# Which product tiles of the CIN layers run as split f32r passes, and the vector engine's work order at the end of each step

A Trainium2 kernel in raw Bass, reviewed for correctness before it was run.

## The reference

~~~python
import numpy as np
import jax
import jax.numpy as jnp
def _softmax(x, axis=-1):
    return jax.nn.softmax(x, axis=axis)
def _gelu(x):
    return jax.nn.gelu(x, approximate=True)
def _silu(x):
    return jax.nn.silu(x)
def _sigmoid(x):
    return jax.nn.sigmoid(x)
def _layernorm(x, axis=-1, eps=1e-05):
    m = jnp.mean(x, axis=axis, keepdims=True)
    v = jnp.var(x, axis=axis, keepdims=True)
    return (x - m) / jnp.sqrt(v + eps)
def _scatter_add(tgt, idx, src, axis=0):
    return tgt.at[idx].add(src)
def _segment_sum(src, seg, n):
    return jax.ops.segment_sum(src, seg, n)
kernel_name = 'mk_dlrm_tower_d1_rec_r8_0567cd'
def setup_inputs(seed: int=0):
    np.random.seed(seed)
    _w = jnp.asarray
    def _rec_inputs():
        import jax
        import jax.numpy as jnp
        _tk = jax.random.key(seed)
        dense_ctx = jax.random.normal(jax.random.fold_in(_tk, 190), (2048, 16), jnp.float32)
        ids = jnp.stack([jax.random.randint(jax.random.fold_in(_tk, 200 + f), (2048,), 0, v, jnp.int32) for f, v in enumerate([125000, 1000, 1000, 12500, 1000, 1000, 1250, 1250, 1250, 125000, 12500, 125000, 12500, 12500, 1250, 1250, 1000, 125000, 125000, 12500, 1250, 1250, 1000, 1250, 125000, 125000, 12500, 1250, 1000, 1250, 1000, 1000])], axis=1)
        tbl_0 = 0.05 * jax.random.normal(jax.random.fold_in(_tk, 500 + 0), (125000, 32), jnp.float32)
        tbl_1 = 0.05 * jax.random.normal(jax.random.fold_in(_tk, 500 + 1), (1000, 32), jnp.float32)
        tbl_2 = 0.05 * jax.random.normal(jax.random.fold_in(_tk, 500 + 2), (1000, 32), jnp.float32)
        tbl_3 = 0.05 * jax.random.normal(jax.random.fold_in(_tk, 500 + 3), (12500, 32), jnp.float32)
        tbl_4 = 0.05 * jax.random.normal(jax.random.fold_in(_tk, 500 + 4), (1000, 32), jnp.float32)
        tbl_5 = 0.05 * jax.random.normal(jax.random.fold_in(_tk, 500 + 5), (1000, 32), jnp.float32)
        tbl_6 = 0.05 * jax.random.normal(jax.random.fold_in(_tk, 500 + 6), (1250, 32), jnp.float32)
        tbl_7 = 0.05 * jax.random.normal(jax.random.fold_in(_tk, 500 + 7), (1250, 32), jnp.float32)
        tbl_8 = 0.05 * jax.random.normal(jax.random.fold_in(_tk, 500 + 8), (1250, 32), jnp.float32)
        tbl_9 = 0.05 * jax.random.normal(jax.random.fold_in(_tk, 500 + 9), (125000, 32), jnp.float32)
        tbl_10 = 0.05 * jax.random.normal(jax.random.fold_in(_tk, 500 + 10), (12500, 32), jnp.float32)
        tbl_11 = 0.05 * jax.random.normal(jax.random.fold_in(_tk, 500 + 11), (125000, 32), jnp.float32)
        tbl_12 = 0.05 * jax.random.normal(jax.random.fold_in(_tk, 500 + 12), (12500, 32), jnp.float32)
        tbl_13 = 0.05 * jax.random.normal(jax.random.fold_in(_tk, 500 + 13), (12500, 32), jnp.float32)
        tbl_14 = 0.05 * jax.random.normal(jax.random.fold_in(_tk, 500 + 14), (1250, 32), jnp.float32)
        tbl_15 = 0.05 * jax.random.normal(jax.random.fold_in(_tk, 500 + 15), (1250, 32), jnp.float32)
        tbl_16 = 0.05 * jax.random.normal(jax.random.fold_in(_tk, 500 + 16), (1000, 32), jnp.float32)
        tbl_17 = 0.05 * jax.random.normal(jax.random.fold_in(_tk, 500 + 17), (125000, 32), jnp.float32)
        tbl_18 = 0.05 * jax.random.normal(jax.random.fold_in(_tk, 500 + 18), (125000, 32), jnp.float32)
        tbl_19 = 0.05 * jax.random.normal(jax.random.fold_in(_tk, 500 + 19), (12500, 32), jnp.float32)
        tbl_20 = 0.05 * jax.random.normal(jax.random.fold_in(_tk, 500 + 20), (1250, 32), jnp.float32)
        tbl_21 = 0.05 * jax.random.normal(jax.random.fold_in(_tk, 500 + 21), (1250, 32), jnp.float32)
        tbl_22 = 0.05 * jax.random.normal(jax.random.fold_in(_tk, 500 + 22), (1000, 32), jnp.float32)
        tbl_23 = 0.05 * jax.random.normal(jax.random.fold_in(_tk, 500 + 23), (1250, 32), jnp.float32)
        tbl_24 = 0.05 * jax.random.normal(jax.random.fold_in(_tk, 500 + 24), (125000, 32), jnp.float32)
        tbl_25 = 0.05 * jax.random.normal(jax.random.fold_in(_tk, 500 + 25), (125000, 32), jnp.float32)
        tbl_26 = 0.05 * jax.random.normal(jax.random.fold_in(_tk, 500 + 26), (12500, 32), jnp.float32)
        tbl_27 = 0.05 * jax.random.normal(jax.random.fold_in(_tk, 500 + 27), (1250, 32), jnp.float32)
        tbl_28 = 0.05 * jax.random.normal(jax.random.fold_in(_tk, 500 + 28), (1000, 32), jnp.float32)
        tbl_29 = 0.05 * jax.random.normal(jax.random.fold_in(_tk, 500 + 29), (1250, 32), jnp.float32)
        tbl_30 = 0.05 * jax.random.normal(jax.random.fold_in(_tk, 500 + 30), (1000, 32), jnp.float32)
        tbl_31 = 0.05 * jax.random.normal(jax.random.fold_in(_tk, 500 + 31), (1000, 32), jnp.float32)
        _rk = jax.random.fold_in(_tk, 7)
        W_top1 = 0.0830455 * jax.random.normal(jax.random.fold_in(_tk, 801), (145, 512), jnp.float32)
        W_top2 = 0.0441942 * jax.random.normal(jax.random.fold_in(_tk, 802), (512, 256), jnp.float32)
        W_top3 = 0.0625 * jax.random.normal(jax.random.fold_in(_tk, 803), (256, 1), jnp.float32)
        b_top1 = jnp.zeros((512,), jnp.float32)
        b_top2 = jnp.zeros((256,), jnp.float32)
        return (dense_ctx, ids, tbl_0, tbl_1, tbl_2, tbl_3, tbl_4, tbl_5, tbl_6, tbl_7, tbl_8, tbl_9, tbl_10, tbl_11, tbl_12, tbl_13, tbl_14, tbl_15, tbl_16, tbl_17, tbl_18, tbl_19, tbl_20, tbl_21, tbl_22, tbl_23, tbl_24, tbl_25, tbl_26, tbl_27, tbl_28, tbl_29, tbl_30, tbl_31, W_top1, b_top1, W_top2, b_top2, W_top3)
    dense_ctx, ids, tbl_0, tbl_1, tbl_2, tbl_3, tbl_4, tbl_5, tbl_6, tbl_7, tbl_8, tbl_9, tbl_10, tbl_11, tbl_12, tbl_13, tbl_14, tbl_15, tbl_16, tbl_17, tbl_18, tbl_19, tbl_20, tbl_21, tbl_22, tbl_23, tbl_24, tbl_25, tbl_26, tbl_27, tbl_28, tbl_29, tbl_30, tbl_31, W_top1, b_top1, W_top2, b_top2, W_top3 = _rec_inputs()
    def _L0_rec_setup():
        import jax, jax.numpy as jnp
        import numpy as np
        def _cin(x, Ws, bs):
            B, F, D = x.shape
            h = x
            directs = []
            n_layers = len(Ws)
            for i, (W, b) in enumerate(zip(Ws, bs)):
                O = W.shape[0]
                H = h.shape[1]
                z = jnp.einsum('bhd,bmd,ohm->bod', h, x, W.reshape(O, H, F))
                z = jax.nn.relu(z + b[None, :, None])
                if i < n_layers - 1:
                    half = O // 2
                    h, direct = (z[:, :half, :], z[:, half:, :])
                else:
                    direct = z
                directs.append(direct)
            out = jnp.concatenate(directs, axis=1)
            return jnp.sum(out, axis=-1)
        key = jax.random.key(seed)
        ks = jax.random.split(key, 4)
        B, F, D = (256, 32, 32)
        x = jax.random.normal(ks[0], (B, F, D), dtype=jnp.float32)
        W0 = jax.random.normal(ks[1], (128, 32 * F), dtype=jnp.float32) * 0.05
        W1 = jax.random.normal(ks[2], (128, 64 * F), dtype=jnp.float32) * 0.05
        W2 = jax.random.normal(ks[3], (1, 64 * F), dtype=jnp.float32) * 0.05
        return {'x': x, 'W0': W0, 'b0': jnp.zeros((128,), jnp.float32), 'W1': W1, 'b1': jnp.zeros((128,), jnp.float32), 'W2': W2, 'b2': jnp.zeros((1,), jnp.float32)}
    _L0_rec_all = _L0_rec_setup()
    _L0_rec_in = {k: v for k, v in _L0_rec_all.items() if k in ('W0', 'b0', 'W1', 'b1', 'W2', 'b2')}
    del _L0_rec_all
    return {'dense_ctx': dense_ctx, 'ids': ids, 'tbl_0': tbl_0, 'tbl_1': tbl_1, 'tbl_2': tbl_2, 'tbl_3': tbl_3, 'tbl_4': tbl_4, 'tbl_5': tbl_5, 'tbl_6': tbl_6, 'tbl_7': tbl_7, 'tbl_8': tbl_8, 'tbl_9': tbl_9, 'tbl_10': tbl_10, 'tbl_11': tbl_11, 'tbl_12': tbl_12, 'tbl_13': tbl_13, 'tbl_14': tbl_14, 'tbl_15': tbl_15, 'tbl_16': tbl_16, 'tbl_17': tbl_17, 'tbl_18': tbl_18, 'tbl_19': tbl_19, 'tbl_20': tbl_20, 'tbl_21': tbl_21, 'tbl_22': tbl_22, 'tbl_23': tbl_23, 'tbl_24': tbl_24, 'tbl_25': tbl_25, 'tbl_26': tbl_26, 'tbl_27': tbl_27, 'tbl_28': tbl_28, 'tbl_29': tbl_29, 'tbl_30': tbl_30, 'tbl_31': tbl_31, 'W_top1': W_top1, 'b_top1': b_top1, 'W_top2': W_top2, 'b_top2': b_top2, 'W_top3': W_top3, 'L0_rec_W0': _L0_rec_in['W0'], 'L0_rec_b0': _L0_rec_in['b0'], 'L0_rec_W1': _L0_rec_in['W1'], 'L0_rec_b1': _L0_rec_in['b1'], 'L0_rec_W2': _L0_rec_in['W2'], 'L0_rec_b2': _L0_rec_in['b2']}
def reference(dense_ctx, ids, tbl_0, tbl_1, tbl_2, tbl_3, tbl_4, tbl_5, tbl_6, tbl_7, tbl_8, tbl_9, tbl_10, tbl_11, tbl_12, tbl_13, tbl_14, tbl_15, tbl_16, tbl_17, tbl_18, tbl_19, tbl_20, tbl_21, tbl_22, tbl_23, tbl_24, tbl_25, tbl_26, tbl_27, tbl_28, tbl_29, tbl_30, tbl_31, W_top1, b_top1, W_top2, b_top2, W_top3, L0_rec_W0, L0_rec_b0, L0_rec_W1, L0_rec_b1, L0_rec_W2, L0_rec_b2):
    import jax
    import jax.numpy as jnp
    def _L0_rec_ref(x, W0, b0, W1, b1, W2, b2):
        import jax, jax.numpy as jnp
        import numpy as np
        def _cin(x, Ws, bs):
            B, F, D = x.shape
            h = x
            directs = []
            n_layers = len(Ws)
            for i, (W, b) in enumerate(zip(Ws, bs)):
                O = W.shape[0]
                H = h.shape[1]
                z = jnp.einsum('bhd,bmd,ohm->bod', h, x, W.reshape(O, H, F))
                z = jax.nn.relu(z + b[None, :, None])
                if i < n_layers - 1:
                    half = O // 2
                    h, direct = (z[:, :half, :], z[:, half:, :])
                else:
                    direct = z
                directs.append(direct)
            out = jnp.concatenate(directs, axis=1)
            return jnp.sum(out, axis=-1)
        return _cin(x, (W0, W1, W2), (b0, b1, b2))
    e = jnp.stack([tbl_0[ids[:, 0]], tbl_1[ids[:, 1]], tbl_2[ids[:, 2]], tbl_3[ids[:, 3]], tbl_4[ids[:, 4]], tbl_5[ids[:, 5]], tbl_6[ids[:, 6]], tbl_7[ids[:, 7]], tbl_8[ids[:, 8]], tbl_9[ids[:, 9]], tbl_10[ids[:, 10]], tbl_11[ids[:, 11]], tbl_12[ids[:, 12]], tbl_13[ids[:, 13]], tbl_14[ids[:, 14]], tbl_15[ids[:, 15]], tbl_16[ids[:, 16]], tbl_17[ids[:, 17]], tbl_18[ids[:, 18]], tbl_19[ids[:, 19]], tbl_20[ids[:, 20]], tbl_21[ids[:, 21]], tbl_22[ids[:, 22]], tbl_23[ids[:, 23]], tbl_24[ids[:, 24]], tbl_25[ids[:, 25]], tbl_26[ids[:, 26]], tbl_27[ids[:, 27]], tbl_28[ids[:, 28]], tbl_29[ids[:, 29]], tbl_30[ids[:, 30]], tbl_31[ids[:, 31]]], axis=1)
    z = _L0_rec_ref(e, L0_rec_W0, L0_rec_b0, L0_rec_W1, L0_rec_b1, L0_rec_W2, L0_rec_b2)
    z = z.reshape(z.shape[0], -1)
    h = jnp.concatenate([z, dense_ctx], axis=1)
    h = jnp.maximum(h @ W_top1 + b_top1, 0.0)
    h = jnp.maximum(h @ W_top2 + b_top2, 0.0)
    y = h @ W_top3
    return y
_drawn_inputs = setup_inputs
def setup_inputs(seed=0):
    import zlib
    import numpy as np
    out = dict(_drawn_inputs(seed))
    spreads = {'b_top1': (0.0, 2.0),
     'b_top2': (0.0, 0.456),
     'L0_rec_b0': (0.0, 0.1),
     'L0_rec_b1': (0.0, 0.1)}
    factors = {'tbl_0': 8.0,
     'tbl_1': 8.0,
     'tbl_2': 8.0,
     'tbl_3': 8.0,
     'tbl_4': 8.0,
     'tbl_5': 8.0,
     'tbl_6': 8.0,
     'tbl_7': 8.0,
     'tbl_8': 8.0,
     'tbl_9': 8.0,
     'tbl_10': 8.0,
     'tbl_11': 8.0,
     'tbl_12': 8.0,
     'tbl_13': 8.0,
     'tbl_14': 8.0,
     'tbl_15': 8.0,
     'tbl_16': 8.0,
     'tbl_17': 8.0,
     'tbl_18': 8.0,
     'tbl_19': 8.0,
     'tbl_20': 8.0,
     'tbl_21': 8.0,
     'tbl_22': 8.0,
     'tbl_23': 8.0,
     'tbl_24': 8.0,
     'tbl_25': 8.0,
     'tbl_26': 8.0,
     'tbl_27': 8.0,
     'tbl_28': 8.0,
     'tbl_29': 8.0,
     'tbl_30': 8.0,
     'tbl_31': 8.0,
     'L0_rec_W0': 8.0,
     'L0_rec_W1': 3.619,
     'L0_rec_W2': 8.0,
     'dense_ctx': 3.653}
    for name, (base, spread) in spreads.items():
        noise = np.random.default_rng([zlib.crc32(name.encode()), seed]).standard_normal(out[name].shape)
        drawn = base * np.exp(spread * noise) if base else spread * noise
        out[name] = jnp.asarray(drawn.astype(out[name].dtype))
    for name, factor in factors.items():
        out[name] = (out[name] * factor).astype(out[name].dtype)
    return out
~~~

## The kernel before

This version passed the check below.

~~~python
import concourse.bass as bass
from concourse import mybir
from contextlib import ExitStack
def build(nc, dense_ctx, ids, tables, W_top1, b_top1, W_top2, b_top2, W_top3,
          W0, b0, W1, b1, W2, b2, out):
    f32 = mybir.dt.float32
    f32r = mybir.dt.float32r
    i32 = mybir.dt.int32
    ALU = mybir.AluOpType
    ACT = mybir.ActivationFunctionType
    AX = mybir.AxisListType
    BATCH, F = ids.shape
    D = tables[0].shape[1]
    ND = dense_ctx.shape[1]
    O = W0.shape[0]
    H = O // 2
    P = 128
    NBLK = BATCH // P
    DS = 8
    SPB = D // DS
    NSUP = NBLK * SPB
    W = DS * P
    HW = W // 2
    QW = W // 4
    OFF = (0, 0, F // 2, F // 2)
    FAR = (3, 7, 11, 15)
    NX, NH = 4, 4
    TURN = 4
    T1, T2 = W_top1.shape[1], W_top2.shape[1]
    M1, M2 = T1 // P, T2 // P
    L1 = [(i, t) for i in range(NX) for t in range(NH)]
    L0 = [0, None, 1, 2, 3]
    N0, N1 = len(L0), len(L1)
    STEP = N1 + N0
    PLAIN, CUT = 0, 1
    CUTS = (1, 3, 6, 9, 11, 13, 15)
    FOLD = N1 + L0.index(None)
    KIND = [CUT if p in CUTS or p == FOLD else PLAIN for p in range(STEP)]
    RING = [4, 4]
    NRAW = 2
    assert all(SPB * KIND.count(k) % RING[k] == 0 for k in (PLAIN, CUT))
    assert SPB * KIND.count(CUT) % NRAW == 0
    GRP = 2
    LOW_AFTER = 2
    PE_IN, DVE_IN, HI_IN = 4, 6, 6
    AFTER = {PE_IN: [0], PE_IN + 1: [1]}
    def runs(n, f):
        start = 0
        for p in range(1, n + 1):
            if p == n or any(b != a + 1 for a, b in zip(f(p - 1), f(p))):
                yield start, p - start
                start = p
    def x_row(i, p):
        b, r = divmod(p, 32)
        return (r + OFF[b] + (FAR[b] if i is None else i)) % F
    def PIECES(t):
        k = TURN * t
        return [(0, k, P - 16), (P - 16, P - 16 + k, 16 - k), (P - k, 0, k)]
    NPIECES = 3 * (NH - 1)
    NARR = 1 + 6 + sum(1 for i in L0 if i is not None for b in range(4) for _ in
                       runs(32, lambda r: (x_row(i, 32 * b + r), x_row(None, 32 * b + r)))) \
        + sum(1 for i, t in L1 for _ in runs(P, lambda p: (x_row(i, p), (p + TURN * t) % H)))
    ctx = ExitStack()
    with ctx:
        def sb(name, shape, dt=f32):
            return ctx.enter_context(nc.sbuf_tensor(name, shape, dt))
        def ps(name, shape):
            return ctx.enter_context(nc.psum_tensor(name, shape, f32))
        def sem(name):
            return ctx.enter_context(nc.semaphore(name))
        ids_all = sb("ids_all", [P, NBLK * F], i32)
        ids_cur = sb("ids_cur", [P, F], i32)
        dense_all = sb("dense_all", [P, NBLK * ND])
        e_gather = sb("e_gather", [P, F * D])
        e_work = sb("e_work", [P, D, P])
        dense_work = sb("dense_work", [P, 32])
        xs = sb("xs", [P, 2, NX, W])
        y_arr = sb("y_arr", [P, W])
        xh = sb("xh", [P, HW])
        xm = sb("xm", [P, HW])
        xq = sb("xq", [P, 4, QW])
        hs = sb("hs", [P, 2, NH, W])
        plain = sb("plain", [P, RING[PLAIN], W])
        raw = sb("raw", [P, NRAW, W])
        high = sb("high", [P, RING[CUT], W], f32r)
        low = sb("low", [P, RING[CUT], W], f32r)
        direct = sb("direct", [P, W])
        dsum = sb("dsum", [P, 2, P])
        z1h = sb("z1h", [P, HW])
        v2 = sb("v2", [P, QW])
        r2 = sb("r2", [P, QW])
        acc2 = sb("acc2", [P, QW])
        zs = sb("zs", [P, BATCH])
        zsx = sb("zsx", [64, BATCH])
        NPL, NCU = KIND.count(PLAIN), KIND.count(CUT) - 1
        w_plain = sb("w_plain", [P, NPL, O])
        w_high = sb("w_high", [P, NCU, O], f32r)
        w_low = sb("w_low", [P, NCU, O], f32r)
        w_fold = sb("w_fold", [P, 2, O], f32r)
        w2q = sb("w2q", [P, 2, P])
        wt1a = sb("wt1a", [P, T1])
        wt1b = sb("wt1b", [64, T1])
        wt2 = sb("wt2", [P, M1, T2])
        wt3 = sb("wt3", [P, M2])
        b0c = sb("b0c", [P, 1])
        b1c = sb("b1c", [P, 1])
        b2c = sb("b2c", [4, 1])
        bt1 = sb("bt1", [P, M1])
        bt2 = sb("bt2", [P, M2])
        ident = sb("ident", [P, P])
        low_rows = sb("low_rows", [P, 1])
        sel4 = sb("sel4", [P, 4])
        stage = hs[:, :, :, :].rearrange("p a b c -> p (a b c)")
        w0s = stage[:, 0:F * F]
        w1s = stage[:, F * F:F * F + H * F]
        w1p = stage[:, F * F + H * F:F * F + 2 * H * F]
        w0p = stage[:, F * F + 2 * H * F:F * F + 2 * H * F + (N0 + 1) * P]
        fold_at = F * F + 2 * H * F + (N0 + 1) * P
        wf, wf_high, wf_low = (stage[:, fold_at + k * 16:fold_at + k * 16 + 16] for k in range(3))
        h1 = stage[:, 0:M1 * HW].rearrange("p (m c) -> p m c", m=M1)
        h2 = stage[:, M1 * HW:(M1 + M2) * HW].rearrange("p (m c) -> p m c", m=M2)
        y_xm = [(y_arr[:, :], xm[:, :]), (hs[:, 1, NH - 2, :], hs[:, 1, NH - 1, 0:HW])]
        x_halves = [xh[:, :], hs[:, 1, NH - 1, HW:W]]
        y = stage[0:1, (M1 + M2) * HW:(M1 + M2) * HW + BATCH]
        Z0 = ps("Z0", [P, W])
        Z1 = ps("Z1", [P, W])
        TP = ps("TP", [P, 2 * HW])
        G = ps("G", [P, HW])
        S = ps("S", [P, HW])
        ids_in = sem("ids_in")
        dense_in = sem("dense_in")
        w_in = sem("w_in")
        small_in = sem("small_in")
        const_ready = sem("const_ready")
        ident_ready = sem("ident_ready")
        cleared = sem("cleared")
        masked = sem("masked")
        wf_step = sem("wf_step")
        pool_step = sem("pool_step")
        gathered = sem("gathered")
        pool_held = sem("pool_held")
        sp_held = sem("sp_held")
        e_ready = sem("e_ready")
        w_arranged = sem("w_arranged")
        w_turned = sem("w_turned")
        w_cut = sem("w_cut")
        w_ready = sem("w_ready")
        t_done = sem("t_done")
        t_evac = sem("t_evac")
        dense_ready = sem("dense_ready")
        plain_done = sem("plain_done")
        raw_done = sem("raw_done")
        high_done = sem("high_done")
        low_done = sem("low_done")
        used = [sem("plain_used"), sem("cut_used")]
        h_ready = sem("h_ready")
        d0_ready = sem("d0_ready")
        y_in = [sem("y_in0"), sem("y_in1")]
        x_in = [[None] + [sem(f"x_in{slot}_{i}") for i in range(1, NX)] for slot in range(2)]
        h_in = [sem("h_in0"), sem("h_in1")]
        z1h_ready = sem("z1h_ready")
        d1_ready = sem("d1_ready")
        summed = sem("summed")
        zs_low = sem("zs_low")
        zs_high = sem("zs_high")
        g_done = sem("g_done")
        v_done = sem("v_done")
        s_done = sem("s_done")
        r_ready = sem("r_ready")
        r_free = sem("r_free")
        zs_ready = sem("zs_ready")
        top1_done = sem("top1_done")
        h1_ready = sem("h1_ready")
        top2_done = sem("top2_done")
        h2_ready = sem("h2_ready")
        top3_done = sem("top3_done")
        y_ready = sem("y_ready")
        y_out = sem("y_out")
        def count(kind, n, s, last, p):
            return n * (SPB * KIND.count(kind)) + fixed(kind, s, last, p)
        def fixed(kind, s, last, p):
            l0 = KIND[N1:].count(kind)
            return 2 * l0 + s * KIND.count(kind) + KIND[:p].count(kind) \
                - (l0 if last and s == SPB - 1 else 0)
        def window(s, last, into):
            yield from ((s, p) for p in range(into, STEP if more(s, last) else N1))
            if not (last and s == SPB - 1):
                yield from ((s + 1, p) for p in range(into))
        def more(s, last):
            return not (last and s + 2 >= SPB)
        def arrangement(sup):
            src = e_gather[:, :].rearrange("p (f d) -> p d f", d=D)[:, sup * DS:(sup + 1) * DS, :]
            dst = e_work[:, sup * DS:(sup + 1) * DS, :].rearrange("p d (h b r) -> p d h b r", h=2, b=2)
            for half, first, to, n in ((0, 0, 0, F), (1, F // 2, 0, F // 2), (1, 0, F // 2, F // 2)):
                yield (dst[:, :, half, :, to:to + n],
                       src[:, :, first:first + n].unsqueeze(2).to_broadcast([P, DS, 2, n]))
        def columns(p):
            return slice(0, HW) if p == FOLD else slice(0, W)
        block = ctx.enter_context(nc.Block())
        @block.sync
        def _(sp):
            sp.dma_start(ids_all[:, :].rearrange("p (n f) -> p n f", f=F),
                         ids.rearrange("(n p) f -> p n f", p=P)).then_inc(ids_in, 16)
            sp.dma_start(dense_all[:, :].rearrange("p (n f) -> p n f", f=ND),
                         dense_ctx.rearrange("(n p) f -> p n f", p=P)).then_inc(dense_in, 16)
            sp.dma_start(w0s, W0).then_inc(w_in, 16)
            sp.dma_start(w1s[0:H, :], W1[H:O, :]).then_inc(w_in, 16)
            sp.dma_start(w1s[H:O, :], W1[0:H, :]).then_inc(w_in, 16)
            loads = [
                (b0c[:, :], b0.rearrange("(p a) -> p a", a=1)),
                (b1c[0:H, :], b1[H:O].rearrange("(p a) -> p a", a=1)),
                (b1c[H:O, :], b1[0:H].rearrange("(p a) -> p a", a=1)),
                (b2c[:, :], b2.rearrange("(p a) -> p a", a=1).to_broadcast([4, 1])),
                (wt1a[0:H, :], W_top1[H:2 * H, :]),
                (wt1a[H:O, :], W_top1[0:H, :]),
                (wt2[:, :, :], W_top2.rearrange("(k p) n -> p k n", p=P)),
                (wt3[:, :], W_top3.rearrange("(k p) a -> p (k a)", p=P)),
                (bt1[:, :], b_top1.rearrange("(k p) -> p k", p=P)),
                (bt2[:, :], b_top2.rearrange("(k p) -> p k", p=P)),
            ]
            for dst, src in loads:
                sp.dma_start(dst, src, allow_slow_non_contiguous=dst.shape[-1] < 8)\
                    .then_inc(small_in, 16)
            sp.wait_ge(const_ready, 3)
            w2v = W2.rearrange("a (h m) -> (a h) m", m=F)
            for q in range(4):
                half, c = divmod(q, 2)
                for at, n in runs(F, lambda r: (x_row(0, 32 * q + r),)):
                    m = x_row(0, 32 * q + at)
                    sp.dma_start(w2q[half * H:(half + 1) * H, c, 32 * q + at:32 * q + at + n],
                                 w2v[:, m:m + n]).then_inc(small_in, 16)
            sp.dma_start(wt1b[0:ND, :], W_top1[2 * H + 1:2 * H + 1 + ND, :]).then_inc(small_in, 16)
            sp.dma_start(wt1b[32:36, :], W_top1[2 * H:2 * H + 1, :].to_broadcast([4, T1])).then_inc(small_in, 16)
            def wait(semaphore, value):
                sp.wait_ge(semaphore, value)
                sp.sem_inc(sp_held, 1)
            def spread_y(slot, m, used, y_dst, xm_dst):
                x0 = xs[:, slot, 0, :]
                wait(t_evac, m * GRP + GRP)
                used()
                for b in range(4):
                    src = 64 * (b // 2) + FAR[b]
                    sp.dma_start(y_dst[32 * b:32 * b + 32, :], x0[src:src + 32, :]).then_inc(y_in[slot], 16)
                for half in range(2):
                    sp.dma_start(xm_dst[64 * half:64 * half + 64, :],
                                 x0[64 - 64 * half:128 - 64 * half, half * HW:(half + 1) * HW])\
                        .then_inc(y_in[slot], 16)
            def spread_x(slot, m, used):
                wait(t_evac, m * GRP + GRP)
                for i in range(1, NX):
                    used(i)
                    for b in range(4):
                        src = 64 * (b // 2) + i
                        sp.dma_start(xs[32 * b:32 * b + 32, slot, i, :],
                                     xs[src:src + 32, slot, 0, :]).then_inc(x_in[slot][i], 16)
            def spread_h(slot, m):
                wait(h_ready, m * 2 + 2)
                for t in range(1, NH):
                    for dst, src, n in PIECES(t):
                        sp.dma_start(hs[dst:dst + n, slot, t, :], hs[src:src + n, slot, 0, :])\
                            .then_inc(h_in[slot], 16)
            spread_y(0, 0, lambda: None, *y_xm[0])
            spread_x(0, 0, lambda i: None)
            spread_y(1, 1, lambda: None, *y_xm[1])
            spread_x(1, 1, lambda i: None)
            for m in range(2):
                spread_h(m, m)
            def one_block(n, last):
                for s in range(SPB):
                    if not more(s, last):
                        continue
                    def products(p):
                        wait(plain_done, count(PLAIN, n, s, last, p))
                        wait(raw_done, count(CUT, n, s, last, p))
                    spread_y(s % 2, n * SPB + (s + 2), lambda: products(0), *y_xm[0])
                    spread_x(s % 2, n * SPB + (s + 2), lambda i: products(NH * (i + 1)))
                    spread_h(s % 2, n * SPB + (s + 2))
            with sp.Fori(0, NBLK - 1) as n:
                one_block(n, False)
            one_block(NBLK - 1, True)
            sp.wait_ge(y_ready, BATCH // HW)
            sp.dma_start(out.rearrange("b a -> a b"), y).then_inc(y_out, 16)
            sp.wait_ge(y_out, 16)
        NSMALL = (12 + 6) * 16
        READY = 3 * SPB + 1
        @block.gpsimd
        def _(pool):
            pool.sem_inc(r_free, 1)
            def held():
                pool.sem_inc(pool_held, 1)
            def gather(m, fields):
                held()
                for f in fields:
                    nc.gpsimd.indirect_dma_start(
                        e_gather[:, f * D:(f + 1) * D], None, tables[f],
                        bass.IndirectOffsetOnAxis(ids_cur[:, f:f + 1], 0)).then_inc(gathered, 16)
                pool.wait_ge(gathered, m * (16 * F) + 16 * (fields[-1] + 1))
            nc.gpsimd.memset(wt1b[:, :], 0.0).then_inc(const_ready, 1)
            nc.gpsimd.memset(w2q[:, :, :], 0.0).then_inc(const_ready, 1)
            nc.gpsimd.memset(dense_work[:, :], 0.0).then_inc(const_ready, 1)
            nc.gpsimd.memset(ident[:, :], 0.0).then_inc(pool_step, 1)
            pool.wait_ge(pool_step, 1)
            nc.gpsimd.affine_select(out=ident[:, :], in_=ident[:, :], compare_op=ALU.not_equal,
                                    fill=1.0, base=0, pattern=[[-1, P]], channel_multiplier=1)\
                .then_inc(ident_ready, 1)
            pool.wait_ge(ids_in, 16)
            nc.gpsimd.tensor_copy(ids_cur[:, :], ids_all[:, 0:F]).then_inc(pool_step, 1)
            pool.wait_ge(pool_step, 2)
            gather(0, range(F))
            def arrange(m):
                for sup in range(SPB):
                    for dst, src in arrangement(sup):
                        nc.gpsimd.tensor_copy(dst, src).then_inc(e_ready, 1)
                nc.gpsimd.tensor_copy(dense_work[:, 0:ND], dense_all[:, bass.ds(m * ND, ND)])\
                    .then_inc(e_ready, 1)
                pool.wait_ge(e_ready, m * READY + READY)
            def fetch_ids(m, at):
                nc.gpsimd.tensor_copy(ids_cur[:, :], ids_all[:, bass.ds(m * F, F)])\
                    .then_inc(pool_step, 1)
                at += 1
                pool.wait_ge(pool_step, at)
                return at
            at = fetch_ids(1, 2)
            pool.wait_ge(e_ready, READY)
            gather(1, range(F))
            BEGUN = at
            lo, hi = slice(0, H), slice(H, O)
            def add_direct(rows, count, slot, m, s):
                dst, src = zs[rows, bass.ds(m * P, P)], dsum[rows, slot, :]
                held()
                if s == 0:
                    nc.gpsimd.tensor_copy(dst, src).then_inc(count, 1)
                else:
                    nc.gpsimd.tensor_tensor(dst, dst, src, ALU.add).then_inc(count, 1)
                pool.wait_ge(count, m * SPB + (s + 1))
            def add_both(n, s, last):
                pool.wait_ge(summed, n * SPB + (s + 3))
                add_direct(lo, zs_low, s % 2, n, s)
                if more(s, last):
                    add_direct(hi, zs_high, s % 2, n + (s + 2) // SPB, (s + 2) % SPB)
            def add_layer2(n, s):
                rows = slice(32, 36)
                pool.wait_ge(r_ready, n * SPB + (s + 1))
                if s == 0:
                    held()
                    nc.gpsimd.tensor_copy(acc2[rows, :], r2[rows, :]).then_inc(r_free, 1)
                else:
                    nc.gpsimd.tensor_tensor(acc2[rows, :], acc2[rows, :], r2[rows, :], ALU.add)\
                        .then_inc(r_free, 1)
                pool.wait_ge(r_free, n * SPB + (1 + s + 1))
                if s == SPB - 1:
                    held()
                    nc.gpsimd.tensor_tensor(zsx[rows, bass.ds(n * P, P)], acc2[rows, 0:P],
                                            acc2[rows, P:2 * P], ALU.add).then_inc(zs_ready, 1)
                    pool.wait_ge(zs_ready, n + 1)
            BLOCK = 1
            SPREAD = {1: range(0, 8), 2: range(8, 20), 3: range(20, F)}
            def one_block(n, at, copy, fetch, last):
                for s in range(SPB):
                    if s == 1 and copy:
                        pool.wait_ge(t_done, n * (SPB * GRP) + SPB * GRP)
                        held()
                        arrange(n + 1)
                    if s == 1 and fetch:
                        at = fetch_ids(n + 2, at)
                    if fetch and s in SPREAD:
                        gather(n + 2, SPREAD[s])
                    add_both(n, s, last)
                    add_layer2(n, s)
                return at
            for g in range(2):
                pool.wait_ge(summed, g + 1)
                add_direct(hi, zs_high, g, 0, g)
            with pool.Fori(0, NBLK - 2) as n:
                one_block(n, n * BLOCK + BEGUN, True, True, False)
            at = one_block(NBLK - 2, (NBLK - 2) * BLOCK + BEGUN, True, False, False)
            one_block(NBLK - 1, at, False, False, True)
        @block.scalar
        def _(act):
            def evac_t(slot, q, gi, n_dense, xh_dst):
                act.wait_ge(t_done, gi + (q + 1))
                if q == 0 and n_dense is not None:
                    nc.scalar.activation(zsx[0:ND, bass.ds(n_dense * P, P)],
                                         S[32:32 + ND, QW:QW + P], ACT.Copy).then_inc(dense_ready, 1)
                for c in range(2):
                    rows = slice(32 * (2 * q + c), 32 * (2 * q + c) + 32)
                    nc.scalar.activation(xq[rows, slot, :],
                                         TP[rows, q * HW + c * QW:q * HW + (c + 1) * QW], ACT.Copy)
                half = slice(q * HW, (q + 1) * HW)
                rows = slice(64 * q, 64 * q + 64)
                nc.scalar.activation(xh_dst[rows, :], TP[rows, half], ACT.Copy)
                nc.scalar.activation(xs[:, slot % 2, 0, half], TP[:, half], ACT.Copy)\
                    .then_inc(t_evac, 1)
            def evac_z0(slot, g, tiles, sums):
                act.wait_ge(used[KIND[-1]], tiles + RING[KIND[-1]])
                for part in range(2):
                    nc.scalar.activation(hs[part * H:(part + 1) * H, slot, 0, :], Z0[0:H, :], ACT.Relu,
                                         bias=b0c[0:H, :]).then_inc(h_ready, 1)
                if sums is not None:
                    act.wait_ge(summed, sums)
                nc.scalar.activation(direct[H:O, :], Z0[H:O, :], ACT.Relu,
                                     bias=b0c[H:O, :]).then_inc(d0_ready, 1)
            def high_part(n_before, fix, cols):
                act.wait_ge(raw_done, n_before + (fix + 1))
                act.wait_ge(used[CUT], n_before + (fix + 1))
                nc.scalar.activation(high[:, fix % RING[CUT], cols], raw[:, fix % NRAW, cols], ACT.Copy)\
                    .then_inc(high_done, 1)
            def high_parts(n, last, tiles):
                for s, p in tiles:
                    if KIND[p] == CUT:
                        high_part(n * (SPB * KIND.count(CUT)), fixed(CUT, s, last, p), columns(p))
            act.sem_inc(z1h_ready, 1)
            act.wait_ge(dense_in, 16)
            act.wait_ge(const_ready, 3)
            nc.scalar.activation(dense_work[:, 0:ND], dense_all[:, 0:ND], ACT.Copy).then_inc(e_ready, 1)
            act.wait_ge(small_in, NSMALL)
            act.wait_ge(cleared, 6)
            l0 = [KIND[N1:].count(k) for k in (PLAIN, CUT)]
            for g in range(2):
                for q in range(GRP):
                    evac_t(g, q, g * GRP, 0 if g == 0 else None, x_halves[g])
            for g in range(2):
                for c, p in enumerate(p for p in range(N1, STEP) if KIND[p] == CUT):
                    high_part(0, g * l0[CUT] + c, columns(p))
                evac_z0(g, g, (g + 1) * l0[KIND[-1]], 1 if g else None)
            high_parts(0, False, [(0, p) for p in range(HI_IN)])
            def one_block(n, last):
                for s in range(SPB):
                    g = n * SPB + s
                    tiles = list(window(s, last, HI_IN))
                    lead = HI_IN - PE_IN
                    for p in range(PE_IN, N1):
                        if tiles and (more(s, last) or p + lead < N1):
                            high_parts(n, last, [tiles.pop(0)])
                        for q in AFTER.get(p, []) if more(s, last) else []:
                            if q == 0:
                                for kind, done in ((PLAIN, plain_done), (CUT, raw_done)):
                                    act.wait_ge(done, count(kind, n, s, last, NH))
                            evac_t((s + 2) % 4, q, n * (SPB * GRP) + (s + 2) * GRP,
                                   n + 1 if s + 2 == SPB else None, x_halves[0])
                    act.wait_ge(used[KIND[N1 - 1]],
                                count(KIND[N1 - 1], n, s, last, N1) + RING[KIND[N1 - 1]])
                    act.wait_ge(summed, n * SPB + (s + 2))
                    nc.scalar.activation(direct[0:H, :], Z1[0:H, :], ACT.Relu,
                                         bias=b1c[0:H, :]).then_inc(d1_ready, 1)
                    for half in range(2):
                        last_half = nc.scalar.activation(
                            z1h[half * H:(half + 1) * H, :], Z1[H:O, half * HW:(half + 1) * HW],
                            ACT.Relu, bias=b1c[H:O, :])
                    last_half.then_inc(z1h_ready, 1)
                    high_parts(n, last, tiles[:-lead] if more(s, last) else [])
                    if more(s, last):
                        evac_z0(s % 2, n * SPB + (s + 2), count(KIND[-1], n, s, last, STEP),
                                n * SPB + (s + 2))
                        tiles = tiles[-lead:]
                    high_parts(n, last, tiles)
                    act.wait_ge(s_done, g + 1)
                    act.wait_ge(r_free, g + 1)
                    nc.scalar.activation(r2[32:36, :], S[0:4, 0:QW], ACT.Relu,
                                         bias=b2c[:, :]).then_inc(r_ready, 1)
            with act.Fori(0, NBLK - 1) as n:
                one_block(n, False)
            one_block(NBLK - 1, True)
            with act.Fori(0, BATCH // HW) as c:
                for m in range(M1):
                    act.wait_ge(top1_done, c * M1 + (m + 1))
                    src = (Z0, Z1)[m // 2][:, m % 2 * HW:(m % 2 + 1) * HW]
                    nc.scalar.activation(h1[:, m, :], src, ACT.Relu, bias=bt1[:, m:m + 1])\
                        .then_inc(h1_ready, 1)
                for m in range(M2):
                    act.wait_ge(top2_done, c * M2 + (m + 1))
                    nc.scalar.activation(h2[:, m, :], TP[:, m * HW:(m + 1) * HW], ACT.Relu,
                                         bias=bt2[:, m:m + 1]).then_inc(h2_ready, 1)
                act.wait_ge(top3_done, c + 1)
                nc.scalar.activation(y[:, bass.ds(c * HW, HW)], G[0:1, :], ACT.Copy).then_inc(y_ready, 1)
        @block.vector
        def _(dve):
            nc.vector.memset(zsx[:, :], 0.0).then_inc(cleared, 1)
            nc.vector.memset(sel4[:, :], 0.0).then_inc(cleared, 1)
            dve.wait_ge(cleared, 2)
            for q in range(4):
                nc.vector.memset(sel4[32 * q:32 * q + 32, q:q + 1], 1.0).then_inc(cleared, 1)
            nc.vector.memset(low_rows[:, :], 0.0).then_inc(masked, 1)
            dve.wait_ge(masked, 1)
            for half in range(2):
                nc.vector.memset(low_rows[64 * half + 32:64 * half + 64, :], 1.0).then_inc(masked, 1)
            dve.wait_ge(w_in, 3 * 16)
            narranged = 0
            nc.vector.memset(w0p, 0.0).then_inc(w_arranged, 1)
            dve.wait_ge(w_arranged, 1)
            narranged += 1
            def diagonal(w, a, b, n):
                at = a * F + b
                return w[:, at:at + (F + 1) * (n - 1) + 1:F + 1]
            for t, i in enumerate(L0):
                if i is None:
                    nc.vector.tensor_tensor(wf, diagonal(w0s, 0, F // 2, 16), diagonal(w0s, F // 2, 0, 16),
                                            ALU.add).then_inc(wf_step, 1)
                    dve.wait_ge(wf_step, 1)
                    nc.vector.tensor_copy(wf_high.bitcast(f32r), wf).then_inc(wf_step, 1)
                    dve.wait_ge(wf_step, 2)
                    nc.vector.tensor_tensor(wf_low, wf, wf_high, ALU.subtract).then_inc(wf_step, 1)
                    dve.wait_ge(wf_step, 3)
                    for half in range(2):
                        for k, (part, sign) in enumerate(((wf_high, -1.0), (wf_low, -1.0), (wf_high, 1.0))):
                            at = (t + half * (N0 - t)) * P + 64 * half + 16 * k
                            nc.vector.tensor_scalar(w0p[:, at:at + 16], part, sign, None, ALU.mult)\
                                .then_inc(w_arranged, 1)
                    continue
                pieces = [(p, n, x_row(i, p), x_row(None, p)) for b in range(4) for p, n in
                          ((32 * b + p, n) for p, n in
                           runs(32, lambda r: (x_row(i, 32 * b + r), x_row(None, 32 * b + r))))]
                for p, n, a, b in pieces:
                    dst = w0p[:, t * P + p:t * P + p + n]
                    if a == b:
                        nc.vector.tensor_copy(dst, diagonal(w0s, a, b, n)).then_inc(w_arranged, 1)
                    else:
                        nc.vector.tensor_tensor(dst, diagonal(w0s, a, b, n), diagonal(w0s, b, a, n),
                                                ALU.add).then_inc(w_arranged, 1)
            for tile, (i, t) in enumerate(L1):
                for p, n in runs(P, lambda p: (x_row(i, p), (p + TURN * t) % H)):
                    nc.vector.tensor_copy(w1p[:, tile * P + p:tile * P + p + n],
                                          diagonal(w1s, (p + TURN * t) % H, x_row(i, p), n))\
                        .then_inc(w_arranged, 1)
            dve.wait_ge(w_turned, 2)
            turned = [(Z1, TP)[p // 8][:, p % 8 * O:(p % 8 + 1) * O] for p in range(N1)] \
                + [Z0[:, t * O:(t + 1) * O] for t in range(N0)]
            at = [0, 0]
            parts = []
            for p, (kind, src) in enumerate(zip(KIND, turned)):
                if p == FOLD:
                    continue
                if kind == PLAIN:
                    nc.vector.tensor_copy(w_plain[:, at[PLAIN], :], src).then_inc(w_ready, 1)
                else:
                    nc.vector.tensor_copy(w_high[:, at[CUT], :], src).then_inc(w_cut, 1)
                    parts.append(src)
                at[kind] += 1
            dve.wait_ge(w_cut, NCU)
            for k, src in enumerate(parts):
                nc.vector.tensor_tensor(w_low[:, k, :], src, w_high[:, k, :].bitcast(f32),
                                        ALU.subtract).then_inc(w_ready, 1)
            for half, t in enumerate((FOLD - N1, N0)):
                nc.vector.tensor_copy(w_fold[:, half, :], Z0[:, t * O:(t + 1) * O]).then_inc(w_ready, 1)
            dve.wait_ge(gathered, 16 * F)
            dve.wait_ge(e_ready, 1)
            for sup in range(SPB):
                for dst, src in arrangement(sup):
                    nc.vector.tensor_copy(dst, src).then_inc(e_ready, 1)
            waiting = []
            def low_parts(after=0):
                while waiting and waiting[0][3] >= after:
                    n_before, fix, fold, _ = waiting.pop(0)
                    dve.wait_ge(high_done, n_before + (fix + 1))
                    raw_part, high_part = raw[:, fix % NRAW, :], high[:, fix % RING[CUT], :].bitcast(f32)
                    dst = low[:, fix % RING[CUT], :]
                    if fold:
                        nc.vector.scalar_tensor_tensor(
                            dst[:, 0:HW], raw_part[:, 0:HW], low_rows[:, 0:1], high_part[:, 0:HW],
                            ALU.mult, ALU.subtract).then_inc(low_done, 1)
                    else:
                        nc.vector.tensor_tensor(dst, raw_part, high_part, ALU.subtract)\
                            .then_inc(low_done, 1)
            def product(kind, n_before, fix, in0, in1, fold=False):
                if kind == PLAIN:
                    dve.wait_ge(used[PLAIN], n_before + (fix + 1))
                    nc.vector.tensor_tensor(plain[:, fix % RING[PLAIN], :], in0, in1, ALU.mult)\
                        .then_inc(plain_done, 1)
                else:
                    if fix >= NRAW:
                        dve.wait_ge(low_done, n_before + (fix - NRAW + 1))
                    cols = slice(0, HW) if fold else slice(0, W)
                    nc.vector.tensor_tensor(raw[:, fix % NRAW, cols], in0, in1, ALU.mult)\
                        .then_inc(raw_done, 1)
                waiting[:] = [(*w[:3], w[3] + 1) for w in waiting]
                low_parts(LOW_AFTER)
                if kind == CUT:
                    waiting.append((n_before, fix, fold, 0))
            def layer0(slot, t, n_before, fix, nth, y, xm, xh):
                i = L0[t]
                if t == 0:
                    dve.wait_ge(y_in[slot], nth * (16 * 6) + 16 * 6)
                elif i is not None:
                    dve.wait_ge(x_in[slot][i], nth * (16 * 4) + 16 * 4)
                if i is None:
                    product(KIND[N1 + t], n_before, fix, xh, xm, True)
                else:
                    product(KIND[N1 + t], n_before, fix, xs[:, slot, i, :], y)
            def sum_direct(rows, slot):
                nc.vector.tensor_reduce(dsum[rows, slot, :],
                                        direct[rows, :].rearrange("p (d b) -> p b d", b=P),
                                        AX.X, ALU.add).then_inc(summed, 1)
            def tiles_of(n, last, tiles):
                for s, p in tiles:
                    n_before, fix = n * (SPB * KIND.count(KIND[p])), fixed(KIND[p], s, last, p)
                    if p >= N1:
                        layer0(s % 2, p - N1, n_before, fix,
                               n * (SPB // 2) + (s + 2) // 2, *y_xm[0], x_halves[0])
                        continue
                    if p == 0:
                        per = 16 * NPIECES
                        dve.wait_ge(h_in[s % 2], n * (per * SPB // 2) + per * (s // 2 + 1))
                    i, t = L1[p]
                    product(KIND[p], n_before, fix, xs[:, s % 2, i, :], hs[:, s % 2, t, :])
            for g in range(2):
                for t in range(N0):
                    kind = KIND[N1 + t]
                    layer0(g, t, 0, g * KIND[N1:].count(kind) + KIND[N1:N1 + t].count(kind), 0, *y_xm[g],
                           x_halves[g])
            dve.wait_ge(d0_ready, 1)
            sum_direct(slice(H, O), 0)
            tiles_of(0, False, [(0, p) for p in range(DVE_IN)])
            low_parts()
            dve.wait_ge(d0_ready, 2)
            sum_direct(slice(H, O), 1)
            def one_block(n, last):
                for s in range(SPB):
                    tiles_of(n, last, window(s, last, DVE_IN))
                    low_parts()
                    dve.wait_ge(g_done, n * SPB + (s + 1))
                    nc.vector.tensor_tensor(v2[:, :], G[:, 0:QW], xq[:, s, :], ALU.mult)\
                        .then_inc(v_done, 1)
                    dve.wait_ge(d1_ready, n * SPB + (s + 1))
                    if more(s, last):
                        dve.wait_ge(d0_ready, n * SPB + (s + 3))
                        dve.wait_ge(zs_high, n * SPB + (s + 1))
                        sum_direct(slice(0, O), s % 2)
                    else:
                        dve.wait_ge(zs_low, n * SPB + (s - 1))
                        sum_direct(slice(0, H), s % 2)
            with dve.Fori(0, NBLK - 1) as n:
                one_block(n, False)
            one_block(NBLK - 1, True)
        @block.tensor
        def _(pe):
            for kind in (PLAIN, CUT):
                pe.sem_inc(used[kind], RING[kind])
            pe.wait_ge(ident_ready, 1)
            pe.wait_ge(w_arranged, NARR)
            for t in range(N0 + 1):
                last = nc.tensor.transpose(Z0[:, t * O:(t + 1) * O], w0p[:, t * P:(t + 1) * P],
                                           ident[:, :])
            last.then_inc(w_turned, 1)
            for t in range(N1):
                bank = (Z1, TP)[t // 8]
                last = nc.tensor.transpose(bank[:, t % 8 * O:(t % 8 + 1) * O], w1p[:, t * P:(t + 1) * P],
                                           ident[:, :])
            last.then_inc(w_turned, 1)
            def turn(s, q):
                if s == 0 and q == 0:
                    nc.tensor.matmul(S[32:64, QW:QW + P], dense_work[:, :], ident[:, :],
                                     start=True, stop=True)
                for e in range(4):
                    last = nc.tensor.transpose(TP[:, q * HW + e * P:q * HW + (e + 1) * P],
                                               e_work[:, DS * s + 4 * q + e, :], ident[:, :])
                last.then_inc(t_done, 1)
            def tile(n_before, fix, p):
                Z, first, end = (Z1, 0, N1) if p < N1 else (Z0, N1, STEP)
                kind = KIND[p]
                slot = fix % RING[kind]
                if p == FOLD:
                    passes = [(None, low, low_done)]
                elif kind == PLAIN:
                    passes = [(w_plain, plain, plain_done)]
                else:
                    passes = [(w_high, high, high_done), (w_low, high, None), (w_high, low, low_done)]
                w = sum(1 for q in range(p) if KIND[q] == kind and q != FOLD)
                for k, (wt, features, done) in enumerate(passes):
                    if done is not None:
                        pe.wait_ge(done, n_before + (fix + 1))
                    for b in range(2):
                        cols = slice(b * HW, (b + 1) * HW)
                        weights = w_fold[:, b, :] if p == FOLD else wt[:, w, :]
                        last = nc.tensor.matmul(Z[:, cols], weights,
                                                features[:, slot, slice(0, HW) if p == FOLD else cols],
                                                start=(p == first and k == 0),
                                                stop=(p == end - 1 and k == len(passes) - 1))
                last.then_inc(used[kind], 1)
            pe.wait_ge(w_ready, NPL + NCU + 2)
            for g in range(2):
                pe.wait_ge(e_ready, 1 + 3 * (g + 1))
                for q in range(GRP):
                    if g:
                        pe.wait_ge(t_evac, q + 1)
                    turn(g, q)
            pe.wait_ge(small_in, NSMALL)
            pe.wait_ge(cleared, 6)
            for g in range(2):
                if g:
                    pe.wait_ge(d0_ready, g)
                for t in range(N0):
                    kind = KIND[N1 + t]
                    tile(0, g * KIND[N1:].count(kind) + KIND[N1:N1 + t].count(kind), N1 + t)
            def layer2_products(n, s):
                pe.wait_ge(z1h_ready, n * SPB + (s + 2))
                for c in range(2):
                    last = nc.tensor.matmul(G[:, 0:QW], w2q[:, c, :], z1h[:, c * QW:(c + 1) * QW],
                                            start=(c == 0), stop=(c == 1))
                last.then_inc(g_done, 1)
            def tile_of(n, s, last, p):
                if p == 0:
                    pe.wait_ge(z1h_ready, n * SPB + (s + 1))
                if p == N1:
                    pe.wait_ge(d0_ready, n * SPB + (s + 2))
                tile(n * (SPB * KIND.count(KIND[p])), fixed(KIND[p], s, last, p), p)
            for p in range(PE_IN):
                tile_of(0, 0, False, p)
            def one_block(n, last):
                for s in range(SPB):
                    after = (s, N1 + 2) if more(s, last) else (s + 1, 1)
                    for here, p in window(s, last, PE_IN):
                        tile_of(n, here, last, p)
                        for q in AFTER.get(p, []) if here == s and more(s, last) else []:
                            if q == 0 and s + 2 == SPB:
                                pe.wait_ge(e_ready, n * READY + 2 * READY)
                            pe.wait_ge(t_evac, n * (SPB * GRP) + (s + 1) * GRP + (q + 1))
                            turn((s + 2) % SPB, q)
                        if (here, p) == after:
                            layer2_products(n, s)
                    if last and s == SPB - 1:
                        layer2_products(n, s)
                    pe.wait_ge(v_done, n * SPB + (s + 1))
                    nc.tensor.matmul(S[0:4, 0:QW], sel4[:, :], v2[:, :], start=True, stop=True)\
                        .then_inc(s_done, 1)
            with pe.Fori(0, NBLK - 1) as n:
                one_block(n, False)
            one_block(NBLK - 1, True)
            pe.wait_ge(z1h_ready, NSUP + 1)
            with pe.Fori(0, BATCH // HW) as c:
                per = HW // P
                pe.wait_ge(zs_ready, c * per + per)
                pe.wait_ge(zs_low, c * (per * SPB) + per * SPB)
                pe.wait_ge(zs_high, c * (per * SPB) + per * SPB)
                pe.wait_ge(dense_ready, c * per + per)
                for m in range(M1):
                    dst = (Z0, Z1)[m // 2][:, m % 2 * HW:(m % 2 + 1) * HW]
                    nc.tensor.matmul(dst, wt1a[:, m * P:(m + 1) * P], zs[:, bass.ds(c * HW, HW)],
                                     start=True, stop=False)
                    nc.tensor.matmul(dst, wt1b[:, m * P:(m + 1) * P], zsx[:, bass.ds(c * HW, HW)],
                                     start=False, stop=True).then_inc(top1_done, 1)
                for k in range(M1):
                    pe.wait_ge(h1_ready, c * M1 + (k + 1))
                    for m in range(M2):
                        last = nc.tensor.matmul(TP[:, m * HW:(m + 1) * HW], wt2[:, k, m * P:(m + 1) * P],
                                                h1[:, k, :], start=(k == 0), stop=(k == M1 - 1))
                        if k == M1 - 1:
                            last.then_inc(top2_done, 1)
                for k in range(M2):
                    pe.wait_ge(h2_ready, c * M2 + (k + 1))
                    last = nc.tensor.matmul(G[0:1, :], wt3[:, k:k + 1], h2[:, k, :],
                                            start=(k == 0), stop=(k == M2 - 1))
                last.then_inc(top3_done, 1)
_INS = (["dense_ctx", "ids"] + [f"tbl_{f}" for f in range(32)]
        + ["W_top1", "b_top1", "W_top2", "b_top2", "W_top3"]
        + [f"L0_rec_{w}" for w in ("W0", "b0", "W1", "b1", "W2", "b2")])
def kernel(**inputs):
    import numpy as _np
    import concourse.bacc as _bacc
    from concourse import mybir as _mybir
    from concourse.bass_utils import run_bass_kernel_spmd as _run
    nc = _bacc.Bacc("TRN2", target_bir_lowering=False, num_devices=1)
    arrays, aps = {}, {}
    for name in _INS:
        a = _np.ascontiguousarray(inputs[name])
        arrays[f"in_{name}"] = a
        aps[name] = nc.dram_tensor(f"in_{name}", a.shape, _mybir.dt.from_np(a.dtype), kind="ExternalInput").ap()
    batch = inputs["ids"].shape[0]
    out = nc.dram_tensor("out_y", (batch, 1), _mybir.dt.float32, kind="ExternalOutput").ap()
    build(nc, aps["dense_ctx"], aps["ids"], [aps[f"tbl_{f}"] for f in range(32)],
          *[aps[name] for name in _INS[34:]], out)
    r = _run(nc, [arrays], core_ids=[0])
    return r.results[0]["out_y"]
~~~

## The change

The kernel runs some feature-product tiles as plain fp32 matmuls and the tiles in `CUTS` as three passes over a high part and a low part, so the split tiles should be spaced evenly over a step. The change spreads them as 1, 3, 6, 9, 12, 15 and 19, which moves one split tile from layer 1 into layer 0 and keeps eight split tiles per step with the fold. On VectorE the layer-2 product `v2` now goes ahead of the flush of outstanding low parts, so that PE's selector matmul and the `r2` path behind it start sooner.

~~~diff
--- before.py
+++ after.py
@@ -32,9 +32,9 @@
     L0 = [0, None, 1, 2, 3]
     N0, N1 = len(L0), len(L1)
     STEP = N1 + N0
     PLAIN, CUT = 0, 1
-    CUTS = (1, 3, 6, 9, 11, 13, 15)
+    CUTS = (1, 3, 6, 9, 12, 15, 19)
     FOLD = N1 + L0.index(None)
     KIND = [CUT if p in CUTS or p == FOLD else PLAIN for p in range(STEP)]
     RING = [4, 4]
     NRAW = 2
@@ -615,12 +615,12 @@
             sum_direct(slice(H, O), 1)
             def one_block(n, last):
                 for s in range(SPB):
                     tiles_of(n, last, window(s, last, DVE_IN))
-                    low_parts()
                     dve.wait_ge(g_done, n * SPB + (s + 1))
                     nc.vector.tensor_tensor(v2[:, :], G[:, 0:QW], xq[:, s, :], ALU.mult)\
                         .then_inc(v_done, 1)
+                    low_parts()
                     dve.wait_ge(d1_ready, n * SPB + (s + 1))
                     if more(s, last):
                         dve.wait_ge(d0_ready, n * SPB + (s + 3))
                         dve.wait_ge(zs_high, n * SPB + (s + 1))
~~~

## The check

The check is the build for the chip, then a run in the instruction-level simulator with its race detector on. The run must end, and the outputs must be finite and agree with the reference within bounds. The ways it can end:

A. it passes
B. a data race: two accesses to the same memory (SBUF, PSUM or DRAM) that nothing orders, a PSUM bank conflict among them
C. a semaphore race: a wait that different increments can meet, or an increment or clear that is not ordered with a wait and can change what the wait sees
D. deadlock or hang: instructions wait on each other for ever, whether the build finds the cycle, the simulator stops, or the run times out
E. NaN or inf turns up in an output or on the way
F. wrong values: finite, but they differ from the reference by more than the check allows
G. a read of memory that was never written or still holds another tile's data, or an access out of bounds
H. the build refuses the kernel: no space, an operand or instruction that the hardware rules do not allow, or a check of the builder such as low-precision accumulation
I. the chip stops the program with an error

## The review, before the run

**Counts after the new CUTS.** N1 = 16, N0 = 5, STEP = 21 and FOLD = 17. CUT tiles are 1, 3, 6, 9, 12, 15, 17 and 19, so there are 8 CUT and 13 PLAIN per step, as before. Both ring asserts hold (4·13 and 4·8 divide by 4). The sizes of `w_plain`, `w_high` and `w_low` do not change. Tile 19 gets weight index 6 of NCU = 7 in both the preparation loop and `tile`.

**Prologue.** Layer 0 now has 2 CUT and 3 PLAIN tiles. DVE, ACT and PE all index it through `KIND[N1:].count(kind)`, and `fixed` starts from `2 * l0`, so the slots agree. `evac_z0` still waits on the PLAIN count. Tile 20 is the last into Z0 and PE is in order, so tile 19's passes are finished by then.

**raw ring (2 slots).** A CUT product waits for the low part two CUT tiles back. That low part is issued after two later products (`LOW_AFTER`). Alternate CUT tiles are at least 4 products apart, including the wraps 19→1' and 15→1', so it is always issued in time.

**high/low ring (4 slots).** `high(3')` precedes `evac_z0` on ACT and needs only tile 15 consumed. `high(1')` needs tile 12. No cycle here.

**plain ring.** A product that sits between a CUT product and its low part needs a plain tile that PE consumes before that CUT tile. Safe.

**xs, y, hs refills.** SP's `products(...)` thresholds use the same `count`. Only product instructions read `xs`, so moving low parts does not matter.

**v2, G, dsum.** `g_done`, `v_done` and the `summed` waits are unchanged.

**The moved `low_parts()`.** DVE now executes `dve.wait_ge(g_done, n * SPB + (s + 1))` with whatever is still in `waiting` not issued. What is left there decides the outcome.

- Ordinary step: the window ends with (s+1, 0..5). CUT tile 3 reaches age 2 at product 5, so its low part goes out inside `product`. The list is empty and the move does nothing.
- Last block, s = 2: the window is (2, 6..15) then (3, 0..5). Tile 15's low part goes out after (3, 1), and the list is empty again.
- Last block, s = 3: `more` is false and no next step follows, so the window is (3, 6..15). Tile 15 is CUT. `product` calls `low_parts(LOW_AFTER)` and only then appends tile 15 at age 0. Its low part is still pending at the end of the window.

Working out that last step with n = 15:

1. DVE waits for `g_done` ≥ 15·4 + 4 = 64. The low part of tile 15 stands behind that wait.
2. PE reaches tile 15 with n_before = 480 and fix = 4 + 24 + 5 − 2 = 31. Its third pass waits for `low_done` ≥ 512. DVE has issued 511.
3. The 64th `g_done` comes from `if last and s == SPB - 1: layer2_products(n, s)`, which follows tile 15 in PE order. It also waits for `z1h_ready` ≥ 65.
4. ACT writes that `z1h` only after `used[CUT]` ≥ 512 + 4 = 516, which is the increment on tile 15's last matmul.

So DVE waits for PE, and PE waits for a DVE instruction queued after that wait. Nothing else increments `low_done`, and no slack in the rings helps. In the earlier order the flush stood before the `g_done` wait and issued exactly this low part. Moving tile 13 to 12 does not matter, because tile 15 is CUT in both lists.

**Other outcomes.** All earlier steps run with the same ordering, so no race, uninitialised read or wrong value should show first. Shapes and dtypes are unchanged, so the build has nothing new to refuse on those grounds.

The place that deserves the least trust is `low_parts()` after the `v2` product in the final step.

A 2%, B 1%, C 1%, D 94%, E 0.5%, F 0.5%, G 0.5%, H 0.4%, I 0.1%

Forecast: D.

## The result

The version deadlocked.

~~~text
DeadlockException: Deadlock detected!
simulate(): machine quiescent with 23 timeline(s) still parked — deadlock:
  core 0 I-1101: parked on SemWait { wait: SyncWait { sync_type: semaphore, id: 141, ant_name: Some("summed"), wait_mode: sem_ge_imm, wait_value: Some(66), wait_reg: None }, receive_overhead_ns: 8 }
  core 0 I-1631: parked on SemWait { wait: SyncWait { sync_type: semaphore, id: 126, ant_name: Some("cut_used"), wait_mode: sem_ge_imm, wait_value: Some(516), wait_reg: None }, receive_overhead_ns: 4 }
  core 0 I-2692: parked on SemWait { wait: SyncWait { sync_type: semaphore, id: 144, ant_name: Some("g_done"), wait_mode: sem_ge_imm, wait_value: Some(64), wait_reg: None }, receive_overhead_ns: 7 }
  core 0 I-2694: parked on DeviceAcquire { device: Engine { engine: DVE, component: WAIT_STAGE }, role: OTHER, parts: DeviceParts { mask: 65535, mode: 0 } }
  core 0 I-2696: parked on DeviceAcquire { device: Engine { engine: DVE, component: WAIT_STAGE }, role: OTHER, parts: DeviceParts { mask: 65535, mode: 0 } }
  core 0 I-3857: parked on DeviceAcquire { device: Engine { engine: PE, component: WAIT_STAGE }, role: OTHER, parts: DeviceParts { mask: 65535, mode: 0 } }
  core 0 I-3857: parked on SemWait { wait: SyncWait { sync_type: semaphore, id: 124, ant_name: Some("low_done"), wait_mode: sem_ge_imm, wait_value: Some(512), wait_reg: None }, receive_overhead_ns: 29 }
  core 0 I-3858: parked on DeviceAcquire { device: Engine { engine: PE, component: WAIT_STAGE }, role: OTHER, parts: DeviceParts { mask: 65535, mode: 0 } }
  core 0 I-3860: parked on DeviceAcquire { device: Engine { engine: PE, component: WAIT_STAGE }, role: OTHER, parts: DeviceParts { mask: 65535, mode: 0 } }
  core 0 I-3861: parked on DeviceAcquire { device: Engine { engine: PE, component: WAIT_STAGE }, role: OTHER, parts: DeviceParts { mask: 65535, mode: 0 } }
  core 0 I-3863: parked on DeviceAcquire { device: Engine { engine: PE, component: WAIT_STAGE }, role: OTHER, parts: DeviceParts { mask: 65535, mode: 0 } }
  core 0 I-3866: parked on DeviceAcquire { device: Engine { engine: PE, component: WAIT_STAGE }, role: OTHER, parts: DeviceParts { mask: 65535, mode: 0 } }
  core 0 I-538: parked on SemWait { wait: SyncWait { sync_type: semaphore, id: 155, ant_name: Some("y_ready"), wait_mode: sem_ge_imm, wait_value: Some(4), wait_reg: None }, receive_overhead_ns: 0 }
  Core 0: PE waits for DVE, DVE waits for PE.
  The program has branches, so an instruction said to be still to come may never run.
[cut]
~~~

## The repair

A later version passed the same check. Against the failing version:

~~~diff
--- before.py
+++ after.py
@@ -616,6 +616,8 @@
             def one_block(n, last):
                 for s in range(SPB):
                     tiles_of(n, last, window(s, last, DVE_IN))
+                    if last and s == SPB - 1:
+                        low_parts()
                     dve.wait_ge(g_done, n * SPB + (s + 1))
                     nc.vector.tensor_tensor(v2[:, :], G[:, 0:QW], xq[:, s, :], ALU.mult)\
                         .then_inc(v_done, 1)
~~~

## Why

**The fault.** The change moved the bare `low_parts()` in DVE's `one_block` from before `dve.wait_ge(g_done, n * SPB + (s + 1))` to after the `v2` multiply. In the last step of the last block (n = 15, s = 3), one low part is still in `waiting` at that point.

The window there is `range(into, STEP if more(s, last) else N1)` with DVE_IN = 6 and nothing following, so it covers tiles 6 to 15. Tile 15 is in `CUTS`. `product` calls `low_parts(LOW_AFTER)` first and then runs `waiting.append((n_before, fix, fold, 0))`, so no later product ages tile 15's entry. Tile 12's low part went out at tile 14, which leaves only tile 15.

In code order, each engine stands as follows.

1. **DVE:** raw product of tile 15, wait for `g_done` ≥ 15·4 + 4 = 64, `v2`, then tile 15's low part. The waiter stands ahead of the instruction that others need.
2. **PE:** tile 15 has n_before = 15·32 = 480 and fix = 4 + 24 + 5 − 2 = 31. Its third pass waits for `low_done` ≥ 512. `layer2_products`, which posts the 64th `g_done`, comes after tile 15 under `if last and s == SPB - 1:`.
3. **ACT:** before writing `z1h` it waits for `used[CUT]` ≥ 512 + RING 4 = 516. The 516th count is on tile 15's last matmul.

DVE therefore waits for PE's `layer2_products`. PE stands at tile 15 and waits for the low part that DVE has queued behind its wait.

The message shows all three values: `g_done` 64, `low_done` 512 and `cut_used` 516. It sums up "PE waits for DVE, DVE waits for PE." The other named waits are downstream. `summed` 66 is `add_both` on GpSimd at n = 15, s = 3 (60 + 6), and `y_ready` 4 is SP before the output DMA.

Other steps escape. Their windows end with tiles 0 to 5 of the next step, and tile 3 reaches age 2 at tile 5. The list is then empty when the moved call is reached, which includes s = 2 of the last block.

**The repair.** The two added lines, `if last and s == SPB - 1:` and `low_parts()`, issue tile 15's low part before the `g_done` wait in the one step that leaves one over. PE can then finish tile 15, ACT can write `z1h`, PE can post `g_done`, and DVE goes on. This restores the order of the earlier passing version in that step, so it cures the cycle and does not merely silence the check. The `low_parts()` left after `v2` then finds an empty list in every step.

**What has nothing to do with it.** The repaired version keeps `CUTS = (1, 3, 6, 9, 12, 15, 19)` and passed, so the new spacing is not at fault. In layer 1 the old list also ended at 15, and by the same trace moving the call alone would deadlock with it (not run).

**Not settled.** The message prints the values waited for, not the values reached, so `low_done` at 511 and `g_done` at 63 come from the code. Which instructions I-2694 and I-2696 are is not shown. No run shows whether the move saves time; by the trace it changes nothing outside the step the repair puts back.

## On a chip

Yes, by the code: the cycle is made of semaphore waits in the program, so on a chip the kernel would also never finish (not run there). The Trainium skill, "PSUM — Partial Sum Buffer", says VectorE's and ScalarE's queues are strict FIFO and matmuls keep program order, and its page "Debugging Trainium Hangs" lists an unsatisfiable set of semaphore waits as a cause of hangs.

## The review in hindsight

The review was right, in cause, step and letter. The deciding step was to ask what is still in `waiting` when DVE reaches the `g_done` wait, and to answer it for each kind of step: an ordinary one, s = 2 of the last block, and s = 3 of the last block. The third gave the leftover: "`product` calls `low_parts(LOW_AFTER)` and only then appends tile 15 at age 0." Its values 64, 512 and 516 are the ones the tool printed. It also cleared the new `CUTS`, which the repaired run bears out.

Two side remarks are loose, though their conclusions stand. "Alternate CUT tiles are at least 4 products apart, including the wraps 19→1' and 15→1'" names pairs that are not two CUT tiles apart; the wraps that matter are 17→1' and 19→3' in an ordinary step, and 12→1' and 15→3' where layer 0 is skipped. "Only product instructions read `xs`" overlooks the DMAs in `spread_y` and `spread_x`, which read `xs[:, slot, 0, :]`; the move does not touch them.

## What to carry to other kernels

When a flush of deferred work is moved past a wait, list what the deferred queue holds at that wait in every kind of step, the final one included, where no following work drains it. Here the flush did nothing in all steps but the last, and there it held the one instruction that the other engine needed in order to post the awaited semaphore. For each item left over, follow its consumer in that engine's code order and see whether the awaited increment stands behind it.
